# A change to a kernel

A Trainium2 kernel in raw Bass. Each change is traced through the code before it is run; then its result is given, and at the end why.

## The inputs

From the reference program:

~~~python
kernel_name = 'mk_adaln_d2_jaxref_r8_f3e6c4'
~~~

The reference program's inputs, by name, type and shape:

~~~text
L0_attn_x: float32 [1, 2048, 256]
L0_attn_Wq: float32 [256, 256]
L0_attn_Wk: float32 [256, 16]
L0_attn_Wv: float32 [256, 16]
L0_attn_Wo: float32 [256, 256]
L0_attn_bo: float32 [256]
L0_ffn_gate_weight: float32 [8, 256]
L0_ffn_wi: float32 [8, 256, 1024]
L0_ffn_wo: float32 [8, 1024, 256]
L0_c: float32 [1, 256]
L0_wmod: float32 [256, 1536]
L1_attn_W_in: float32 [256, 768]
L1_attn_b_in: float32 [768]
L1_attn_W_out: float32 [256, 256]
L1_attn_b_out: float32 [256]
L1_attn_gamma: float32 [256]
L1_attn_beta: float32 [256]
L1_ffn_gate_w: float32 [8, 256]
L1_ffn_w1: float32 [8, 512, 256]
L1_ffn_w2: float32 [8, 256, 512]
L1_ffn_w3: float32 [8, 512, 256]
L1_c: float32 [1, 256]
L1_wmod: float32 [256, 1536]
~~~

## The kernel

This version passes the check below. Parts that the changes do not touch are left out, as marked.

~~~python
import concourse.bass as bass
from concourse import mybir
from contextlib import ExitStack
FP = mybir.dt.float32
BF = mybir.dt.bfloat16
U32 = mybir.dt.uint32
ALU = mybir.AluOpType
ACT = mybir.ActivationFunctionType
AX = mybir.AxisListType
P = 128
T = 2048
D = 256
NT = T // P
KH = D // P
# ... lines 15 to 17 left out
QC = 512
NC = T // QC
TQ = QC // P
# ... lines 21 to 24 left out
E = 8
F0, CAP = 1024, 320
F1 = 512
BLK = 128
NB = (2 * T + E * (BLK - 1)) // BLK
# ... lines 30 to 51 left out
        last = nc.vector.bn_stats(k.stats[:, i, :], k.x[:, i, :])
    step(last)
    for i in tiles:
        last = nc.vector.bn_aggr(k.mv[:, i, :], k.stats[:, i, :])
# ... lines 56 to 60 left out
    last = nc.vector.bn_stats(k.stats[:, i, :], k.x[:, i, :])
# ... lines 62 to 76 left out
        last = nc.vector.tensor_scalar(k.h[:, i, :], k.x[:, i, :], k.mv[:, i, 0:1], k.rstd[:, i:i + 1],
                                       ALU.subtract, ALU.mult)
# ... lines 79 to 91 left out
        last = nc.scalar.activation(k.h[:, i, :], k.x[:, i, :], ACT.Identity, bias=k.nbias[:, i:i + 1],
                                    scale=k.rstd[:, i:i + 1])
# ... lines 94 to 101 left out
    for half in range(KH):
# ... lines 103 to 113 left out
RING = 3
# ... lines 115 to 181 left out
def phase_front(nc, k, a, sem, sb):
    groups, units, chunks, pairs, halves, start, upto, entries, NPRE, per_unit = front_schedule()
    at = {e: r for r, e in enumerate(entries)}
# ... lines 185 to 191 left out
    with ctx:
        sc = [ctx.enter_context(nc.psum_tensor(f"f_s{s}", [P, 2, QC], FP)) for s in range(2)]
        ring = [ctx.enter_context(nc.psum_tensor(f"f_r{s}", [P, QC], FP)) for s in range(RING)]
# ... lines 195 to 206 left out
        hT = k.h[:, 2 * TQ:4 * TQ, :].rearrange("p i d -> p (i d)").rearrange("p (s t n) -> p s t n", s=2, t=KH)
# ... lines 208 to 224 left out
        c_in, wmod_in = sem("f_c_in"), [sem(f"f_wmod_in{n}") for n in range(2)]
# ... lines 226 to 232 left out
        tp_done, hT_ready, pj_done, part_done = sem("f_tp_done"), sem("f_hT_ready"), sem("f_pj_done"), sem("f_part_done")
# ... lines 234 to 243 left out
        def bank(r):
# ... lines 245 to 248 left out
        def _(pe):
# ... lines 250 to 252 left out
            def turn(c):
                pe.wait_ge(xh_ready, c + 1)
                if c:
                    pe.wait_ge(hT_ready, 2 * c)
                for half in range(KH):
# ... lines 258 to 260 left out
                    last.then_inc(tp_done, 1)
            def project(c, j):
                pe.wait_ge(hT_ready, 2 * c + 2)
# ... lines 264 to 276 left out
            def vals(r, c):
                free(r)
                pe.wait_ge(hT_ready, 2 * c + 2)
# ... lines 280 to 284 left out
            def mod_rows(r, n):
                free(r)
                pe.wait_ge(wmod_in[1], 16)
                for t in range(KH):
                    last = nc.tensor.matmul(bank(r)[:, 0:D], silu_c[:, t, :], wmod[:, t, D * n:D * (n + 1)],
                                            start=(t == 0), stop=(t == KH - 1))
                last.then_inc(ring_done, 1)
# ... lines 292 to 308 left out
            def first_pass(r, n):
# ... lines 310 to 316 left out
                maxima_product(bank(r)[:, 0:w], s, hs, qt, ck, w).then_inc(ring_done, 1)
# ... lines 318 to 355 left out
            def values(u):
# ... lines 357 to 371 left out
            pe.wait_ge(wmod_in[0], 16)
# ... lines 373 to 426 left out
        def _(act):
# ... lines 428 to 432 left out
            def copy_turned(c):
                if c >= 2:
                    act.wait_ge(ring_done, at[("V", c - 2)] + 1)
                for half in range(KH):
                    act.wait_ge(tp_done, 2 * c + half + 1)
                    nc.scalar.activation(hT[:, c % 2, half, :], sc[0][:, half, :], ACT.Identity,
                                         bias=modcol[:, 0, half:half + 1], scale=modcol[:, 1, half:half + 1]).then_inc(hT_ready, 1)
            def piece(c, step, j):
# ... lines 441 to 444 left out
                else:
                    if c >= 2:
                        act.wait_ge(spilled[step], 16 * (c - 1))
                    nc.scalar.copy(parts[:, c % 2, step, j, :], pj[j]).then_inc(part_done, 1)
            def copy_mod(r, n):
                act.wait_ge(ring_done, r + 1)
                nc.scalar.copy(k.mod[:, 0, n, :], bank(r)[:, 0:D]).then_inc(ring_used[r % RING], 1)
            def copy_norm(r, i):
                act.wait_ge(ring_done, r + 1)
                nc.scalar.copy(onT[:, i % 2, :, :].rearrange("p t n -> p (t n)"),
                               bank(r)[:, 0:D]).then_inc(ring_used[r % RING], 1)
# ... lines 456 to 461 left out
            def copy_out(s):
# ... lines 463 to 465 left out
                nc.scalar.copy(oT[c][:, g, :], ot[:, :]).then_inc(o_copied, 1)
# ... lines 467 to 473 left out
            for c in range(NC):
# ... lines 475 to 478 left out
                if c < BY_DVE:
                    for j in range(2):
                        act.wait_ge(rest_done, 4 * c + j + 1)
                        nc.scalar.copy(parts[:, c % 2, 1, j, :], rest[:, j, :]).then_inc(part_done, 1)
# ... lines 483 to 510 left out
        def _(dve):
# ... lines 512 to 515 left out
            def normal(c):
                dve.wait_ge(rstd1_ready, c + 1)
                if c >= 2:
                    dve.wait_ge(tp_done, 2 * (c - 1))
# ... lines 520 to 524 left out
            def copy_v(r, c):
                dve.wait_ge(ring_done, r + 1)
                nc.vector.tensor_copy(vaug[:, TQ * c:TQ * (c + 1), 0:HD],
                                      bank(r)[:, 0:TQ * HD].rearrange("p (i d) -> p i d", d=HD)).then_inc(ring_used[r % RING], 1)
# ... lines 529 to 541 left out
            def maxima(r, n):
# ... lines 543 to 550 left out
                else:
                    nc.vector.reduce_max(mpart[:, s % 2, hs, t, ck:ck + 1], bank(r)[:, 0:w], AX.X).then_inc(ring_used[r % RING], 1)
# ... lines 553 to 566 left out
            def add_out(r, i):
                dve.wait_ge(ring_done, r + 1)
                dve.wait_ge(bias_added, i // TQ + 1)
                nc.vector.tensor_tensor(k.x[:, i, :], k.x[:, i, :], bank(r)[:, 0:D], ALU.add).then_inc(ring_used[r % RING], 1)
# ... lines 571 to 626 left out
        def _(sp):
# ... lines 628 to 632 left out
            sp.dma_start(wmod[:, :, 0:2 * D], wm[:, :, 0:2 * D]).then_inc(wmod_in[0], 16)
# ... lines 634 to 639 left out
            sp.dma_start(wmod[:, :, 2 * D:MODS * D], wm[:, :, 2 * D:MODS * D]).then_inc(wmod_in[1], 16)
# ... lines 641 to 673 left out
        def _(pool):
# ... lines 675 to 683 left out
            nc.gpsimd.tensor_scalar(minus[:, 0, :], k.ident[:, :], -1.0, None, ALU.mult).then_inc(minus_set, 1)
            for n in range(1, 3):
                nc.gpsimd.tensor_scalar(minus[:, n, :], k.ident[:, :], kpart[:, n:n + 1], None, ALU.mult).then_inc(minus_set, 1)
# ... lines 687 to 734 left out
def load_weights0(sp, k, a, e, s):
    sp.dma_start(k.wi[:, s, :, :], a.L0_ffn_wi[e, :, :].rearrange("(t p) n -> p t n", p=P)).then_inc(k.w_in0[s], 16)
# ... lines 737 to 748 stand in the diff
        sp.dma_start(raw[:, 1024 * m:1024 * (m + 1)].rearrange("p (f d) -> p f d", f=F1 // P),
                     w[e, :, :].rearrange("(f p) d -> p f d", p=P)).then_inc(k.raw_in[e], 16)
# ... lines 751 to 760 stand in the diff
        else:
            src = 2048 + F1 * (j % 2) + P * (2 * half + j // 2)
# ... lines 763 to 769 stand in the diff
        in_offset=bass.IndirectOffsetOnAxis(ap=k.tok_of[:, b:b + 1], axis=0)).then_inc(k.x_in1[b % 2], 16)
def load_mix(sp, k, a):
    def load(dst, src):
        sp.dma_start(dst, src).then_inc(k.mix_in, 16)
    load(k.w_in[:, :, :], a.L1_attn_W_in.rearrange("(t p) n -> p t n", p=P))
    load(k.b_kv[:, :], a.L1_attn_b_in[D:3 * D].partition_broadcast(P))
    load(k.rot_t[:, :, :, :], a.rot_t.rearrange("(i p) s n -> p i s n", p=P))
# ... lines 777 to 781 left out
SLOT_TILES = [(0, P), (P, P), (2 * P, CAP - 2 * P)]
NS0 = E * len(SLOT_TILES)
def gather_rows0(nc, k, e):
    s = e % 2
    for r, (r0, rn) in enumerate(SLOT_TILES):
        b = len(SLOT_TILES) * e + r
        nc.gpsimd.indirect_dma_start(
            out=k.rows0[0:rn, s, r, :], out_offset=None, in_=k.h_rows,
            in_offset=bass.IndirectOffsetOnAxis(ap=k.tok0[0:rn, b:b + 1], axis=0)).then_inc(k.rows0_in[s], 16)
def phase_router0(nc, k, a, sem):
    NST = len(SLOT_TILES)
    ctx = ExitStack()
    with ctx:
        def sb(name, shape, dt=FP):
            return ctx.enter_context(nc.sbuf_tensor("r0_" + name, shape, dt))
        def psum(name, shape):
# ... lines 798 to 805 stand in the diff
        iota_hi, iota_empty, tok1 = sb("iota_hi", [P, NT]), sb("iota_empty", [P, E, NST]), sb("tok1", [P, 1])
# ... lines 807 to 813 left out
        at_pos, at_blk = sb("at_pos", [P, NT, P], BF), sb("at_blk", [P, NT, NS0], BF)
        code = sb("code", [P, NT, 5, NS0], BF)
        w_part, w_left = sb("w_part", [P, 3, NT], BF), sb("w_left", [P, 2, NT])
        inv = sb("inv", [P, 5, E, NST])
        slot, taken, row = sb("slot", [P, E, NST]), sb("taken", [P, E, NST]), sb("row", [P, E, NST])
        wmod = k.flat1[:, 8192:11264].rearrange("p (t n) -> p t n", t=KH)
# ... lines 820 to 826 stand in the diff
        rows_done, mod_ready = sem("r0_rows_done"), sem("r0_mod_ready")
        block = ctx.enter_context(nc.Block())
        @block.sync
        def _(sp):
            with nc.allow_non_contiguous_dma(reason="2048 numbers, off the critical path"):
                for t in range(KH):
                    sp.dma_start(gT[:, t, :], a.L0_ffn_gate_weight[:, P * t:P * (t + 1)].rearrange("e p -> p e")).then_inc(gate_in, 16)
            load_weights0(sp, k, a, 0, 0)
            sp.dma_start(wmod[:, :, :], a.L1_wmod.rearrange("(t p) n -> p t n", p=P)).then_inc(wmod_in, 16)
# ... lines 836 to 846 left out
        @block.tensor
# ... lines 848 to 857 stand in the diff
                    last = nc.tensor.matmul(tp[n // 2][n % 2][:, :], k.mod[:, 1, GB, P * t:P * (t + 1)],
                                            wmod[:, t, QC * n:QC * (n + 1)], start=(t == 0), stop=(t == KH - 1))
                last.then_inc(rows_done, 1)
            pe.wait_ge(gate_in, 16 * KH)
            for q in range(NC):
                pe.wait_ge(h_ready, q + 1)
                if q >= 2:
                    pe.wait_ge(hT_ready, 2 * (q - 1))
                for last in transpose_quarter(nc, k, k.h, q, tp[q % 2]):
# ... lines 867 to 882 stand in the diff
            for i in range(NT):
                if i % (NT // 2) == 0:
                    pe.wait_ge(pos_ready, i // (NT // 2) + 1)
                last = invert(pinv[:, :, :, :].rearrange("p c e r -> p (c e r)"), 0, 2, i)
            last.then_inc(tok_done, 1)
            pe.wait_ge(code_ready, 1)
            for i in range(NT):
                last = invert(pinv_w[:, 0:3 * NS0], 2, 5, i)
            last.then_inc(weight_done, 1)
        @block.scalar
        def _(act):
            def turned(q):
# ... lines 895 to 908 stand in the diff
                act.wait_ge(rows_done, n + 1)
                nc.scalar.copy(k.mod[:, 1, 2 * n:2 * n + 2, :].rearrange("p m d -> p (m d)"),
                               tp[n // 2][n % 2][:, :]).then_inc(mod_ready, 1)
        @block.vector
        def _(dve):
# ... lines 914 to 923 left out
            dve.wait_ge(log_done, NC)
# ... lines 925 to 956 left out
            for half in range(2):
                some = slice(NT // 2 * half, NT // 2 * (half + 1))
                tt(at_pos[:, some, :], bcast(iota_pos[:, :], NT // 2), last_bcast(pos[:, some], P),
                   ALU.is_equal).then_inc(pos_ready, 1)
# ... lines 961 to 965 left out
            last.then_inc(code_ready, 1)
# ... lines 967 to 988 left out
        def _(pool):
# ... lines 990 to 993 left out
            numbers(iota_b[:, :], [[1, NS0]], 0, 0)
# ... lines 995 to 997 left out
            for r in range(NST - 1):
                numbers(iota_empty[:, :, r], [[2 * P, E]], T + P * r, 1)
# ... lines 1000 to 1007 stand in the diff
    NST = len(RT)
    ctx = ExitStack()
    with ctx:
        pt = [ctx.enter_context(nc.psum_tensor(f"p5_t{t}", [P, QC], FP)) for t in range(KH)]
        ph = [ctx.enter_context(nc.psum_tensor(f"p5_h{s}", [P, QC], FP)) for s in range(2)]
        pw = [ctx.enter_context(nc.psum_tensor(f"p5_w{s}", [P, QC], FP)) for s in range(2)]
        ring = pt + ph + pw
# ... lines 1015 to 1043 left out
        def _(pe):
            def transposes(i, s):
                e = 2 * i + s
                pe.wait_ge(k.rows0_in[s], i * 16 * NST + 16 * NST)
# ... lines 1048 to 1087 left out
            for n in range(IN_TAIL):
                if n % 6 == 0:
                    pe.wait_ge(k.raw_in[n // 6], 48)
                if n >= 6:
                    pe.wait_ge(k.w_dve if n % 2 else k.w_act, (n - 6) // 2 + 1)
                turn_half(nc, k, ring[n % 6], n).then_inc(k.w_done, 1)
        @block.scalar
        def _(act):
            nc.scalar.activation(unread[:, :], k.rstd[:, 0:1], ACT.Gelu).then_inc(gelu_done, 1)
            act.sem_inc(gelu_done, 1)
            with act.Fori(0, E // 2) as i:
                for s in range(2):
# ... lines 1100 to 1102 left out
                    nc.scalar.copy(rowsT[:, s, 1, :], pt[1][:, 0:CAP]).then_inc(rowsT_ready, 1)
# ... lines 1104 to 1106 left out
            for n in range(0, IN_TAIL, 2):
                act.wait_ge(k.w_done, n + 1)
                nc.scalar.copy(half_of(k, n), ring[n % 6][:, :]).then_inc(k.w_act, 1)
        @block.vector
        def _(dve):
# ... lines 1112 to 1125 left out
            for e in range(E):
                s = e % 2
                if e >= 2:
                    dve.wait_ge(stored[s], 16 * NST * (e // 2))
                for r, (r0, rn) in enumerate(RT):
                    b = NST * e + r
# ... lines 1132 to 1135 left out
            for n in range(1, IN_TAIL, 2):
                dve.wait_ge(k.w_done, n + 1)
# ... lines 1138 to 1143 stand in the diff
                    pool.wait_ge(t_done, e + 1)
                    gather_rows0(nc, k, e + 2)
                for r, (r0, rn) in enumerate(RT):
                    b = NST * e + r
# ... lines 1148 to 1152 left out
            for s in range(2):
                pool.wait_ge(stored[s], 16 * NST * (E // 2))
def phase_router1(nc, k, a, sem):
    ctx = ExitStack()
    with ctx:
        def sb(name, shape, dt=FP):
            return ctx.enter_context(nc.sbuf_tensor("r1_" + name, shape, dt))
        def psum(name, shape):
# ... lines 1161 to 1168 stand in the diff
        best, pri, rest = sb("best", [P, NT]), sb("pri", [P, NT, E]), sb("rest", [P, NT, E])
        desc, iota_b, iota_pos = sb("desc", [P, E]), sb("iota_b", [P, NB]), sb("iota_pos", [P, BLK])
        iota_end, iota_hi, tok1 = sb("iota_end", [P, NB]), sb("iota_hi", [P, 2 * NT]), sb("tok1", [P, 1])
# ... lines 1172 to 1175 left out
        pick, slot = sb("pick", [P, 2, NT, E]), sb("slot", [P, 2 * NT])
        slot_i, blk_of, pos = sb("slot_i", [P, 2 * NT], mybir.dt.int32), sb("blk_of", [P, 2 * NT]), sb("pos", [P, 2 * NT])
        code_of = sb("code_of", [P, 2, NT, 2, NB], BF)
        cmp_b, blk_e = sb("cmp_b", [P, NB, E]), sb("blk_e", [P, NB])
        inv = sb("inv", [P, NB])
# ... lines 1181 to 1189 stand in the diff
        def _(sp):
            with nc.allow_non_contiguous_dma(reason="2048 numbers, off the critical path"):
                for t in range(KH):
                    sp.dma_start(gT[:, t, :], a.L1_ffn_gate_w[:, P * t:P * (t + 1)].rearrange("e p -> p e")).then_inc(gate_in, 16)
# ... lines 1194 to 1200 left out
            sp.wait_ge(gate_in, 16 * KH)
        @block.tensor
# ... lines 1203 to 1215 stand in the diff
                if q >= 2:
                    pe.wait_ge(hT_ready, 2 * (q - 1))
                for last in transpose_quarter(nc, k, k.h, q, tp[q % 2]):
# ... lines 1219 to 1238 stand in the diff
                                            start=(j == 0 and i == 0), stop=(j == 1 and i == NT - 1))
            last.then_inc(inv_done, 1)
        @block.scalar
# ... lines 1242 to 1266 stand in the diff
            step = stepper(dve, k.dve_step, k.dve_steps)
            tt, ts, stt = nc.vector.tensor_tensor, nc.vector.tensor_scalar, nc.vector.scalar_tensor_tensor
# ... lines 1269 to 1275 left out
            dve.wait_ge(log_done, NC)
            step(nc.vector.tensor_copy(lg[:, :, :], plog[:, :, :]))
# ... lines 1278 to 1311 left out
            step(nc.vector.reduce_sum(slot[:, :], pick[:, :, :, :].rearrange("p j i e -> p (j i) e"), AX.X))
            step(nc.vector.tensor_copy(slot_i[:, :], slot[:, :]))
            step(ts(slot_i[:, :], slot_i[:, :], 7, None, ALU.arith_shift_right))
            step(nc.vector.tensor_copy(blk_of[:, :], slot_i[:, :]))
            step(stt(pos[:, :], blk_of[:, :], -float(BLK), slot[:, :], ALU.mult, ALU.add))
            step(tt(at_blk[:, :, :, :].rearrange("p j i b -> p (j i) b"), bcast(iota_b[:, :], 2 * NT),
                    last_bcast(blk_of[:, :], NB), ALU.is_equal))
            flat4 = "p j i b -> p (j i) b"
            step(ts(code_of[:, :, :, 0, :].rearrange(flat4), at_blk[:, :, :, :].rearrange(flat4), tok1[:, 0:1], None, ALU.mult))
            tt(code_of[:, :, :, 1, :].rearrange(flat4), at_blk[:, :, :, :].rearrange(flat4), last_bcast(iota_hi[:, :], NB),
# ... lines 1322 to 1328 stand in the diff
            step(nc.vector.tensor_copy(k.block_expert[:, :], blk_e[:, :]))
            dve.wait_ge(inv_done, 1)
            step(nc.vector.tensor_copy(inv[:, :], pinv[:, 0:NB]))
            step(stt(k.slot1[:, :], pinv[:, NB:2 * NB], float(P), inv[:, :], ALU.mult, ALU.add))
            ts(k.tok_of[:, :], k.slot1[:, :], -1.0, 0.0, ALU.add, ALU.max).then_inc(tok_ready, 1)
        @block.gpsimd
        def _(pool):
# ... lines 1336 to 1339 left out
            numbers(iota_b[:, :], [[1, NB]], 0, 0)
            numbers(iota_pos[:, :], [[1, BLK]], 0, 0)
            numbers(iota_end[:, :], [[BLK, NB]], 0, 0)
            numbers(iota_hi[:, :].rearrange("p (j i) -> p j i", j=2), [[0, 2], [1, NT]], 0, 0)
            numbers(tok1[:, :], [[0, 1]], 1, 1)
# ... lines 1345 to 1352 stand in the diff
        def sb(name, shape, dt=FP):
            return ctx.enter_context(nc.sbuf_tensor("m_" + name, shape, dt))
        def ps(name, shape):
            return ctx.enter_context(nc.psum_tensor("m_" + name, shape, FP))
# ... lines 1357 to 1365 stand in the diff
        w_in, w_out, b_kv, b_out, bq, rot_t = k.w_in, k.w_out, k.b_kv, k.b_out, k.bq, k.rot_t
# ... lines 1367 to 1370 left out
        b_part, b_rest = sb("b_part", [P, 2 * D], BF), sb("b_rest", [P, 2 * D])
        share = sb("share", [P, P], BF)
# ... lines 1373 to 1400 left out
        tp_done, xnT_ready = sem("m_tp_done"), sem("m_xnT_ready")
        k_done, v_done, vals_ready = sem("m_k_done"), sem("m_v_done"), sem("m_vals_ready")
# ... lines 1403 to 1412 left out
        def _(sp):
# ... lines 1414 to 1425 stand in the diff
            nc.gpsimd.memset(share[:, :], 1.0 / 64).then_inc(share_set, 1)
            pool.wait_ge(share_set, 1)
            nc.gpsimd.memset(share[64:P, :], 1.0 / 32).then_inc(share_set, 1)
# ... lines 1429 to 1434 left out
            def turn_products(i):
                pool.wait_ge(prod_ready, i + 1)
                nc.gpsimd.tensor_tensor(prods[:, i, 2:4, :], prods[:, i, 0::3, :], rot_t[:, i, :, :],
# ... lines 1438 to 1474 left out
        def _(dve):
# ... lines 1476 to 1489 left out
            def products(i):
                keys, values = pk[i % 2][:, :], vals[:, i % 2, :]
# ... lines 1492 to 1498 stand in the diff
                kp = keys[:, 0:R2].rearrange("p (n two) -> p n two", two=2)
                vp = values[:, 0:R2].rearrange("p (n two) -> p n two", two=2)
# ... lines 1501 to 1504 left out
            step(nc.vector.tensor_copy(b_part[:, :], b_kv[:, :]))
            step(tt(b_rest[64:P, :], b_kv[64:P, :], b_part[64:P, :], ALU.subtract))
            step(nc.vector.tensor_copy(b_part[64:P, :], b_rest[64:P, :]))
            step(tt(b_rest[96:P, :], b_rest[96:P, :], b_part[96:P, :], ALU.subtract))
            nc.vector.tensor_copy(b_part[96:P, :], b_rest[96:P, :]).then_inc(bpart_ready, 1)
# ... lines 1510 to 1575 left out
            dve.wait_ge(rstd3_ready, NC)
        @block.scalar
# ... lines 1578 to 1584 stand in the diff
                ln_normal(nc, act, inner, q, bias2_ready, normal_h)
            def turned(q):
                for half in range(KH):
                    act.wait_ge(tp_done, 2 * q + half + 1)
                    nc.scalar.activation(xnT[:, half, QC * q:QC * (q + 1)], tp[half][:, :], ACT.Identity,
                                         bias=k.beta[:, half:half + 1], scale=k.gamma[:, half:half + 1]).then_inc(xnT_ready, 1)
            def squares(i):
                for s in range(2):
# ... lines 1593 to 1595 left out
                    else:
                        act.wait_ge(vals_ready, i + 1)
# ... lines 1598 to 1603 left out
            nc.scalar.copy(wqT[:, :, :].rearrange("p t n -> p (t n)"), pwc[:, :]).then_inc(wqT_ready, 1)
# ... lines 1605 to 1609 left out
            for n in range(AT_START - 2, AT_START):
                keep_half(n)
            nested(0)
            turned(0)
            outer(3)
            nested(1)
            for q in range(NC):
                squares(TQ * q)
                squares(TQ * q + 1)
                if q + 1 < NC:
                    turned(q + 1)
                squares(TQ * q + 2)
# ... lines 1622 to 1631 stand in the diff
            pe.wait_ge(weights_in, 16 * MIX_LOADS)
            for m in range(KH):
                for t in range(KH):
                    last = nc.tensor.transpose(pwc[:, D * m + P * t:D * m + P * (t + 1)],
                                               w_in[:, t, P * m:P * (m + 1)], k.ident[:, :])
            last.then_inc(q_done, 1)
            for n in range(IN_TAIL, AT_START):
                if n % 6 == 0:
                    pe.wait_ge(k.raw_in[n // 6], 48)
                if n >= IN_TAIL + 2:
                    pe.wait_ge(k.w_act, n - 1 - BY_DVE0)
                turn_half(nc, k, ring[n % 2], n).then_inc(k.w_done, 1)
            def turn(q):
# ... lines 1645 to 1647 left out
                for last in transpose_quarter(nc, k, xn, q, tp):
                    last.then_inc(tp_done, 1)
            def keys_values(i):
                pe.wait_ge(xnT_ready, 2 * (i // TQ) + 2)
# ... lines 1652 to 1660 stand in the diff
                pe.wait_ge(trig_ready, TQ * (q + 1))
                pe.wait_ge(w_ready, q + 1)
                pe.wait_ge(k.w_act, AT_START - BY_DVE0)
                for j in range(TQ):
                    last = nc.tensor.matmul(pA[32 * j:32 * (j + 1), :], w_tok[:, TQ * q + j, :],
# ... lines 1666 to 1672 left out
            for q in range(NC):
# ... lines 1674 to 1678 left out
                if q >= 2:
                    sum_products(q - 2)
# ... lines 1681 to 1690 stand in the diff
                    last = nc.tensor.matmul(pwc[:, D * t:D * (t + 1)], wqT[:, m, P * t:P * (t + 1)], w_sc[:, m, :],
                                            start=(m == 0), stop=(m == KH - 1))
            last.then_inc(wc_done, 1)
# ... lines 1694 to 1699 stand in the diff
            for i in range(NT):
                if i >= 2:
                    pe.wait_ge(y_used, i - 1)
                for t in range(KH):
# ... lines 1704 to 1715 stand in the diff
    with ctx:
# ... lines 1717 to 1719 left out
        py = [ctx.enter_context(nc.psum_tensor(f"e1_y{s}", [P, D], FP)) for s in range(2)]
        pw = ctx.enter_context(nc.psum_tensor("e1_w", [P, 3, NB], FP))
        w_row = ctx.enter_context(nc.sbuf_tensor("w_row", [P, NB], FP))
        w_part = ctx.enter_context(nc.sbuf_tensor("w_part", [P, NB], FP))
        w_done = sem("e1_w_done")
        written = sem("e1_written")
        xb, x_in = k.xb, k.x_in1
        def small(name, shape, dt=FP):
            return ctx.enter_context(nc.sbuf_tensor("e1_" + name, shape, dt))
# ... lines 1729 to 1756 left out
        def _(pe):
# ... lines 1758 to 1797 left out
            def slot_weights():
# ... lines 1799 to 1804 left out
                last.then_inc(w_done, 1)
# ... lines 1806 to 1818 left out
        def _(act):
            def rows(i, s):
                b = 2 * i + s
                act.wait_ge(t_done, b + 1)
                nc.scalar.copy(xT[:, s, :, :], px[:, :, :]).then_inc(xT_ready, 1)
# ... lines 1824 to 1829 left out
            def gate_weights(i, s):
                e = act.value_load(k.block_expert[0:1, bass.ds(2 * i + s, 1)], min_val=0, max_val=E - 1)
                nc.scalar.copy(wg[:, s, :], k.w1T[:, e, 0, :]).then_inc(wg_ready, 1)
# ... lines 1833 to 1850 left out
        def _(dve):
# ... lines 1852 to 1896 left out
            def slot_weights():
                dve.wait_ge(w_done, 1)
# ... lines 1899 to 1927 left out
        def _(pool):
# ... lines 1929 to 1935 left out
                    out=k.sum1, out_offset=bass.IndirectOffsetOnAxis(ap=k.row_of[:, b:b + 1], axis=0),
                    in_=y[:, s, :], in_offset=None, compute_op=ALU.add).then_inc(stored[s], 16)
            for b in range(NB + 4):
                if 2 <= b < NB:
                    pool.wait_ge(t_done, b - 1)
                    gather_row1(nc, k, b)
                if b >= 4:
                    scatter(b - 4, b % 2)
            pool.wait_ge(stored[0], 16 * (PAIRS + 1))
# ... lines 1945 to 1971 left out
    a.rot_t = aps["rot_t"]
    return a
def build(nc, a, out, upto=99):
    ctx = ExitStack()
    with ctx:
        def sem(name):
            return ctx.enter_context(nc.semaphore(name))
# ... lines 1979 to 1982 left out
        def sbuf(stack, name, shape, dt=FP):
            return stack.enter_context(nc.sbuf_tensor("k_" + name, shape, dt))
# ... lines 1985 to 2002 left out
        k.ident = sbuf(ctx, "ident", [P, P])
        k.ident_bf = sbuf(ctx, "ident_bf", [P, P], BF)
        k.maskq = sbuf(ctx, "maskq", [P, P], BF)
        k.before = sbuf(ctx, "before", [P, P], BF)
# ... lines 2007 to 2014 left out
        k.flat1 = k.w1T[:, :, :, :].rearrange("p e m n -> p (e m n)")
        k.rot_t = sbuf(ctx, "rot_t", [P, NT, 2, 2 * ROT])
        k.raw_in = [sem(f"raw_in{e}") for e in range(E)]
        k.w_done, k.w_act, k.w_dve = sem("w_done"), sem("w_act"), sem("w_dve")
        mixer = ExitStack()
        k.w_in = sbuf(mixer, "w_in", [P, KH, 3 * D])
# ... lines 2021 to 2096 left out
~~~

## The check

Each version is built for the chip and then run in the instruction-level simulator with its race detector on. The run must end, and the outputs must be finite and agree with the reference within bounds. A version can fail by a data race, a semaphore race, a deadlock, NaN or inf, wrong values, a read of memory that it has not written, or a refusal by the build. The simulator fills memory that was never written with NaN and refuses most reads of bytes that still belong to an earlier tile.

## Change 1, to the kernel above

~~~diff
--- before.py
+++ after.py
@@ -737,12 +737,12 @@
     sp.dma_start(k.wo_e[:, s, :, :], a.L0_ffn_wo[e, :, :].rearrange("(t p) n -> p t n", p=P)).then_inc(k.w_in0[s], 16)
 MIX_LOADS = 8
 HALVES = 6 * E
+TURNED = [0, 1, 2, 3, 5, 4, 6, 7]
 def raw_of(k, e):
-    if e < 4:
-        return k.flat1[:, 3072 * (4 + e):3072 * (5 + e)]
-    if e in (5, 6):
-        return k.flat1[:, 3072 * (e + 1):3072 * (e + 2)]
-    return k.rot_t[:, :, :, :].rearrange("p i s n -> p (i s n)")[:, 0:3072]
+    if e in (4, 7):
+        return k.rot_t[:, :, :, :].rearrange("p i s n -> p (i s n)")[:, 0:3072]
+    slot = {0: 4, 1: 5, 2: 6, 3: 7, 5: 4, 6: 7}[e]
+    return k.flat1[:, 3072 * slot:3072 * (slot + 1)]
 def load_raw(sp, k, a, e):
     raw = raw_of(k, e)
     for m, w in enumerate((a.L1_ffn_w1, a.L1_ffn_w3)):
@@ -751,10 +751,10 @@
     sp.dma_start(raw[:, 2048:3072].rearrange("p (t f) -> p t f", t=KH),
                  a.L1_ffn_w2[e, :, :].rearrange("(t p) f -> p t f", p=P)).then_inc(k.raw_in[e], 16)
 def half_of(k, n):
-    return k.flat1[:, 512 * n:512 * (n + 1)]
+    at = 6 * TURNED[n // 6] + n % 6
+    return k.flat1[:, 512 * at:512 * (at + 1)]
 def turn_half(nc, k, bank, n):
-    e, m, half = n // 6, n // 2 % 3, n % 2
-    raw = raw_of(k, e)
+    raw, m, half = raw_of(k, TURNED[n // 6]), n // 2 % 3, n % 2
     for j in range(4):
         if m < 2:
             src = 1024 * m + D * j + P * half
@@ -763,7 +763,7 @@
         last = nc.tensor.transpose(bank[:, P * j:P * (j + 1)], raw[:, src:src + P], k.ident[:, :])
     return last
 BY_DVE0 = 6
-IN_TAIL, AT_START, REST = 12, 24, 40
+IN_TAIL, AT_START, IN_SUMS, IN_MIX = 12, 24, 30, 36
 def gather_row1(nc, k, b):
     nc.gpsimd.indirect_dma_start(
         out=k.xb[:, b % 2, :], out_offset=None, in_=k.h_rows,
@@ -798,8 +798,10 @@
             return ctx.enter_context(nc.psum_tensor("r0_" + name, shape, FP))
         tp = [[psum(f"tp{s}{t}", [P, QC]) for t in range(KH)] for s in range(2)]
         plog, prank, ptot = psum("plog", [P, NT, E]), psum("prank", [P, NT, E]), psum("ptot", [P, NT, E])
-        pinv, pinv_w = psum("pinv", [P, 2, E, NST]), tp[1][1]
-        gT = sb("gT", [P, KH, E])
+        plT = psum("plT", [P, QC])
+        pinv = plT[:, 0:2 * NS0].rearrange("p (c e r) -> p c e r", c=2, e=E)
+        pinv_w = tp[1][1]
+        gT, lT = sb("gT", [P, KH, E]), sb("lT", [P, 2, QC])
         hT = k.flat1[:, 12288:14336].rearrange("p (s t n) -> p s t n", s=2, t=KH)
         logits, best, diff = sb("logits", [P, NT, E]), sb("best", [P, NT]), sb("diff", [P, NT, E])
         desc, iota_pos, iota_b = sb("desc", [P, E]), sb("iota_pos", [P, P]), sb("iota_b", [P, NS0])
@@ -820,7 +822,7 @@
         gate_in, wmod_in, kept_x, kept_h = sem("r0_gate_in"), sem("r0_wmod_in"), sem("r0_kept_x"), sem("r0_kept_h")
         bias_ready, norm_ready, h_ready = sem("r0_bias_ready"), sem("r0_norm_ready"), sem("r0_h_ready")
         tp_done, hT_ready = sem("r0_tp_done"), sem("r0_hT_ready")
-        log_done = sem("r0_log_done")
+        lT_done, lT_ready, log_done = sem("r0_lT_done"), sem("r0_lT_ready"), sem("r0_log_done")
         iota_ready, chosen_ready, diff_ready, exp_done = sem("r0_iota_ready"), sem("r0_chosen_ready"), sem("r0_diff_ready"), sem("r0_exp_done")
         rank_done, pos_ready, code_ready = sem("r0_rank_done"), sem("r0_pos_ready"), sem("r0_code_ready")
         tok_done, weight_done, tok_ready = sem("r0_tok_done"), sem("r0_weight_done"), sem("r0_tok_ready")
@@ -848,10 +850,17 @@
         def _(pe):
             def logits(q):
                 pe.wait_ge(hT_ready, 2 * q + 2)
+                if q >= 1:
+                    pe.wait_ge(lT_ready, q)
+                for t in range(KH):
+                    last = nc.tensor.matmul(plT[0:E, :], gT[:, t, :], hT[:, q % 2, t, :],
+                                            start=(t == 0), stop=(t == KH - 1))
+                last.then_inc(lT_done, 1)
+            def turn_logits(q):
+                pe.wait_ge(lT_ready, q + 1)
                 for i in range(TQ):
-                    for t in range(KH):
-                        last = nc.tensor.matmul(plog[:, TQ * q + i, :], hT[:, q % 2, t, P * i:P * (i + 1)], gT[:, t, :],
-                                                start=(t == 0), stop=(t == KH - 1))
+                    last = nc.tensor.transpose(plog[:, TQ * q + i, :], lT[0:E, q % 2, P * i:P * (i + 1)],
+                                               k.ident[0:E, 0:E])
                 last.then_inc(log_done, 1)
             def mod_rows(n):
                 for t in range(KH):
@@ -867,16 +876,19 @@
                     last.then_inc(tp_done, 1)
                 if q >= 1:
                     logits(q - 1)
+                if q >= 2:
+                    turn_logits(q - 2)
             logits(NC - 1)
-            pe.wait_ge(wmod_in, 16)
-            mod_rows(0)
+            turn_logits(NC - 2)
+            turn_logits(NC - 1)
             pe.wait_ge(chosen_ready, 1)
             rhs = chosen[:, :, :].rearrange("p i e -> p (i e)")
             nc.tensor.matmul(prank[:, :, :].rearrange("p i e -> p (i e)"), k.before[:, :], rhs, start=True, stop=True)
             nc.tensor.matmul(ptot[:, :, :].rearrange("p i e -> p (i e)"), k.ones_bf[:, :], rhs,
                              start=True, stop=True).then_inc(rank_done, 1)
-            mod_rows(1)
-            mod_rows(2)
+            pe.wait_ge(wmod_in, 16)
+            for n in range(3):
+                mod_rows(n)
             def invert(out, c0, c1, i):
                 return nc.tensor.matmul(out, at_pos[:, i, :], code[:, i, c0:c1, :].rearrange("p c b -> p (c b)"),
                                         start=(i == 0), stop=(i == NT - 1))
@@ -895,14 +907,21 @@
                 for half in range(KH):
                     act.wait_ge(tp_done, 2 * q + half + 1)
                     if half == 0 and q >= 2:
-                        act.wait_ge(log_done, q - 1)
+                        act.wait_ge(lT_done, q - 1)
                     nc.scalar.copy(hT[:, q % 2, half, :], tp[q % 2][half][:, :]).then_inc(hT_ready, 1)
+            def copy_logits(q):
+                act.wait_ge(lT_done, q + 1)
+                if q >= 2:
+                    act.wait_ge(log_done, q - 1)
+                nc.scalar.copy(lT[0:E, q % 2, :], plT[0:E, :]).then_inc(lT_ready, 1)
             for q in range(3):
                 ln_normal(nc, act, k, q, bias_ready, norm_ready)
             turned(0)
             ln_normal(nc, act, k, 3, bias_ready, norm_ready)
             for q in range(1, NC):
                 turned(q)
+                copy_logits(q - 1)
+            copy_logits(NC - 1)
             act.wait_ge(diff_ready, 1)
             nc.scalar.activation(ex[:, :, :], diff[:, :, :], ACT.Exp).then_inc(exp_done, 1)
             for n in range(3):
@@ -1000,8 +1019,7 @@
             numbers(iota_empty[:, :, NST - 1], [[P, E]], 2 * (T + 2 * P * E), 1)
             pool.wait_ge(kept_h, 16 * NC)
             pool.wait_ge(tok_ready, 1)
-            for e in range(2):
-                gather_rows0(nc, k, e)
+            gather_rows0(nc, k, 0)
 def phase_experts0(nc, k, a, sem):
     NI = F0 // P
     RT = SLOT_TILES
@@ -1138,6 +1156,7 @@
                 nc.vector.tensor_copy(half_of(k, n), ring[n % 6][:, :]).then_inc(k.w_dve, 1)
         @block.gpsimd
         def _(pool):
+            gather_rows0(nc, k, 1)
             for e in range(E):
                 s = e % 2
                 if e + 2 < E:
@@ -1161,8 +1180,10 @@
             return ctx.enter_context(nc.psum_tensor("r1_" + name, shape, FP))
         tp = [[psum(f"tp{s}{t}", [P, QC]) for t in range(KH)] for s in range(2)]
         plog, prt = psum("plog", [P, NT, E]), psum("prt", [P, 2, NT * E])
-        pinv, pw = psum("pinv", [P, QC]), psum("pw", [P, QC])
-        ring = [pinv, pw]
+        plT, pw = psum("plT", [P, QC]), psum("pw", [P, QC])
+        pinv = plT
+        ring = [pw, tp[0][0], tp[0][1], tp[1][0]]
+        lT = sb("lT", [P, 2, QC])
         gT = sb("gT", [P, KH, E])
         hT = k.hT1[:, :].rearrange("p (s t n) -> p s t n", s=2, t=KH)
         lg, top, oh, at_blk = k.lg, k.top, k.oh, k.at_blk
@@ -1181,9 +1202,11 @@
         gate_in, kept_h = sem("r1_gate_in"), sem("r1_kept_h")
         bias_ready, norm_ready, h_ready = sem("r1_bias_ready"), sem("r1_norm_ready"), sem("r1_h_ready")
         tp_done, hT_ready, log_done = sem("r1_tp_done"), sem("r1_hT_ready"), sem("r1_log_done")
+        lT_done, lT_ready = sem("r1_lT_done"), sem("r1_lT_ready")
         iota_ready, chosen_ready, rank_done = sem("r1_iota_ready"), sem("r1_chosen_ready"), sem("r1_rank_done")
         delta_ready, exp_done = sem("r1_delta_ready"), sem("r1_exp_done")
-        code_ready, pos_ready = sem("r1_code_ready"), sem("r1_pos_ready")
+        code_ready = sem("r1_code_ready")
+        pos_ready = [sem(f"r1_pos_ready{j}") for j in range(2)]
         inv_done, tok_ready = sem("r1_inv_done"), sem("r1_tok_ready")
         block = ctx.enter_context(nc.Block())
         @block.sync
@@ -1203,13 +1226,18 @@
         def _(pe):
             def logits(q):
                 pe.wait_ge(hT_ready, 2 * q + 2)
+                if q >= 1:
+                    pe.wait_ge(lT_ready, q)
+                for t in range(KH):
+                    last = nc.tensor.matmul(plT[0:E, :], gT[:, t, :], hT[:, q % 2, t, :],
+                                            start=(t == 0), stop=(t == KH - 1))
+                last.then_inc(lT_done, 1)
+            def turn_logits(q):
+                pe.wait_ge(lT_ready, q + 1)
                 for i in range(TQ):
-                    for t in range(KH):
-                        last = nc.tensor.matmul(plog[:, TQ * q + i, :], hT[:, q % 2, t, P * i:P * (i + 1)], gT[:, t, :],
-                                                start=(t == 0), stop=(t == KH - 1))
+                    last = nc.tensor.transpose(plog[:, TQ * q + i, :], lT[0:E, q % 2, P * i:P * (i + 1)],
+                                               k.ident[0:E, 0:E])
                 last.then_inc(log_done, 1)
-            for n in range(REST, REST + 2):
-                turn_half(nc, k, ring[n % 2], n).then_inc(k.w_done, 1)
             pe.wait_ge(gate_in, 16 * KH)
             for q in range(NC):
                 pe.wait_ge(h_ready, q + 1)
@@ -1219,20 +1247,26 @@
                     last.then_inc(tp_done, 1)
                 if q >= 1:
                     logits(q - 1)
+                if q >= 2:
+                    turn_logits(q - 2)
             logits(NC - 1)
+            turn_logits(NC - 2)
+            turn_logits(NC - 1)
             pe.wait_ge(chosen_ready, 1)
             rhs = chosen[:, :, :].rearrange("p i e -> p (i e)")
             nc.tensor.matmul(prt[:, 0, :], k.before[:, :], rhs, start=True, stop=True)
             nc.tensor.matmul(prt[:, 1, :], k.ones_bf[:, :], rhs, start=True, stop=True).then_inc(rank_done, 1)
-            for n in range(REST + 2, HALVES):
-                if n == 6 * (E - 1):
-                    pe.wait_ge(k.raw_in[E - 1], 48)
-                pe.wait_ge(k.w_act, n - 1 - BY_DVE0)
-                turn_half(nc, k, ring[n % 2], n).then_inc(k.w_done, 1)
-            pe.wait_ge(k.w_act, HALVES - BY_DVE0)
+            pe.wait_ge(hT_ready, 2 * NC)
+            for n in range(IN_MIX, HALVES):
+                if n % 6 == 0:
+                    pe.wait_ge(k.raw_in[TURNED[n // 6]], 48)
+                if n >= IN_MIX + 4:
+                    pe.wait_ge(k.w_act, n - 3 - BY_DVE0)
+                turn_half(nc, k, ring[n % 4], n).then_inc(k.w_done, 1)
+            pe.wait_ge(lT_ready, NC)
             pe.wait_ge(code_ready, 1)
             for j in range(2):
-                pe.wait_ge(pos_ready, j + 1)
+                pe.wait_ge(pos_ready[j], 1)
                 for i in range(NT):
                     last = nc.tensor.matmul(pinv[:, 0:2 * NB], k.at_pos[:, j, i, :],
                                             code_of[:, j, i, :, :].rearrange("p s b -> p (s b)"),
@@ -1242,25 +1276,29 @@
         def _(act):
             def keep_half(n):
                 act.wait_ge(k.w_done, n + 1)
-                nc.scalar.copy(half_of(k, n), ring[n % 2][:, :]).then_inc(k.w_act, 1)
+                nc.scalar.copy(half_of(k, n), ring[n % 4][:, :]).then_inc(k.w_act, 1)
             def turned(q):
                 for half in range(KH):
                     act.wait_ge(tp_done, 2 * q + half + 1)
                     if half == 0 and q >= 2:
-                        act.wait_ge(log_done, q - 1)
+                        act.wait_ge(lT_done, q - 1)
                     nc.scalar.copy(hT[:, q % 2, half, :], tp[q % 2][half][:, :]).then_inc(hT_ready, 1)
+            def copy_logits(q):
+                act.wait_ge(lT_done, q + 1)
+                if q >= 2:
+                    act.wait_ge(log_done, q - 1)
+                nc.scalar.copy(lT[0:E, q % 2, :], plT[0:E, :]).then_inc(lT_ready, 1)
             for q in range(3):
                 ln_normal(nc, act, k, q, bias_ready, norm_ready)
             turned(0)
             ln_normal(nc, act, k, 3, bias_ready, norm_ready)
-            turned(1)
-            for n in range(REST, REST + 2):
-                keep_half(n)
-            turned(2)
-            turned(3)
+            for q in range(1, NC):
+                turned(q)
+                copy_logits(q - 1)
+            copy_logits(NC - 1)
             act.wait_ge(delta_ready, 1)
             nc.scalar.activation(k.ex[:, :, :, :], pick[:, :, :, :], ACT.Exp).then_inc(exp_done, 1)
-            for n in range(REST + 2, HALVES):
+            for n in range(IN_MIX, HALVES):
                 keep_half(n)
         @block.vector
         def _(dve):
@@ -1322,7 +1360,7 @@
                ALU.mult).then_inc(code_ready, 1)
             for j in range(2):
                 tt(k.at_pos[:, j, :, :], bcast(iota_pos[:, :], NT), last_bcast(pos[:, NT * j:NT * (j + 1)], BLK),
-                   ALU.is_equal).then_inc(pos_ready, 1)
+                   ALU.is_equal).then_inc(pos_ready[j], 1)
             step(tt(cmp_b[:, :, :], bcast(ends[:, :], NB), last_bcast(iota_end[:, :], E), ALU.is_le))
             step(nc.vector.reduce_sum(blk_e[:, :], cmp_b[:, :, :], AX.X))
             step(nc.vector.tensor_scalar_min(blk_e[:, :], blk_e[:, :], float(E - 1)))
@@ -1345,8 +1383,7 @@
             numbers(k.iota_empty[:, :], [[0, NB]], T, 1)
             pool.wait_ge(kept_h, 16 * NC)
             pool.wait_ge(tok_ready, 1)
-            for b in range(2):
-                gather_row1(nc, k, b)
+            gather_row1(nc, k, 0)
 def phase_mix(nc, k, a, sem):
     ctx = ExitStack()
     with ctx:
@@ -1357,9 +1394,9 @@
         R2 = 2 * ROT
         tp = [ps(f"tp{t}", [P, QC]) for t in range(KH)]
         pk = [ps(f"k{s}", [P, D]) for s in range(2)]
-        pv = [ps(f"v{s}", [P, D]) for s in range(2)]
+        pv = [ps(f"v{s}", [P, QC]) for s in range(2)]
         pA, pw = ps("pA", [P, 4 * R2]), ps("pw", [P, QC])
-        ring = [pA, pw]
+        ring, ring2 = [pA, pw], [pw, pv[0], pv[1]]
         pwc, pbc, pAt = tp[0], tp[1][:, 0:D], tp[1][:, D:D + KH]
         xn = k.flat1[:, 12288:16384].rearrange("p (i d) -> p i d", i=NT)
         xnT = sb("xnT", [P, KH, T])
@@ -1414,12 +1451,13 @@
             xv = k.sum0[0:T, :].rearrange("(i p) d -> p i d", p=P)
             for q in range(NC):
                 sp.dma_start(quarter(k.x, q), xv[:, TQ * q:TQ * (q + 1), :]).then_inc(x_in[q], 16)
+            sp.wait_ge(tp_done, KH * NC)
+            load_raw(sp, k, a, 5)
             sp.wait_ge(trig_ready, NT)
             load_raw(sp, k, a, 4)
             sp.wait_ge(A_done, 1)
-            load_raw(sp, k, a, 5)
             load_raw(sp, k, a, 6)
-            sp.wait_ge(k.w_done, 30)
+            sp.wait_ge(k.w_done, IN_MIX)
             load_raw(sp, k, a, 7)
         @block.gpsimd
         def _(pool):
@@ -1492,7 +1530,7 @@
                 dve.wait_ge(v_done, i + 1)
                 if i >= 2:
                     dve.wait_ge(norm_ready, 2 * (i - 1))
-                nc.vector.tensor_copy(values, pv[i % 2][:, :]).then_inc(vals_ready, 1)
+                nc.vector.tensor_copy(values, pv[i % 2][:, 0:D]).then_inc(vals_ready, 1)
                 dve.wait_ge(vals_ready, i + 1)
                 dve.wait_ge(norm_ready, 2 * i + 1)
                 tt(prods[:, i, 0:2, :].rearrange("p s d -> p (s d)"), keys, values, ALU.mult)
@@ -1578,7 +1616,8 @@
         def _(act):
             def keep_half(n):
                 act.wait_ge(k.w_done, n + 1)
-                nc.scalar.copy(half_of(k, n), ring[n % 2][:, :]).then_inc(k.w_act, 1)
+                bank = ring[n % 2] if n < AT_START else ring2[n % 3]
+                nc.scalar.copy(half_of(k, n), bank[:, :]).then_inc(k.w_act, 1)
             def outer(q):
                 ln_normal(nc, act, k, q, bias_ready, normal_x)
             def nested(q):
@@ -1622,10 +1661,12 @@
                 if q + 2 < NC:
                     nested(q + 2)
                 squares(TQ * q + 3)
+            for n in range(AT_START, IN_SUMS):
+                keep_half(n)
             act.wait_ge(A_ready, 1)
             act.wait_ge(wout_ready, 3)
             nc.scalar.activation(w_sc[:, 1, :], w_out[:, 1, :], ACT.Copy, scale=A[:, 1:2]).then_inc(wsc_ready, 1)
-            for n in range(AT_START, REST):
+            for n in range(IN_SUMS, IN_MIX):
                 keep_half(n)
         @block.tensor
         def _(pe):
@@ -1652,9 +1693,9 @@
                 for out, n, used, done in ((pv, 2, vals_ready, v_done), (pk, 1, prod_ready, k_done)):
                     if i >= 2:
                         pe.wait_ge(used, i - 1)
-                    nc.tensor.matmul(out[i % 2][:, :], share[:, :], b_part[:, D * (n - 1):D * n], start=True, stop=False)
+                    nc.tensor.matmul(out[i % 2][:, 0:D], share[:, :], b_part[:, D * (n - 1):D * n], start=True, stop=False)
                     for t in range(KH):
-                        last = nc.tensor.matmul(out[i % 2][:, :], xnT[:, t, P * i:P * (i + 1)], w_in[:, t, D * n:D * (n + 1)],
+                        last = nc.tensor.matmul(out[i % 2][:, 0:D], xnT[:, t, P * i:P * (i + 1)], w_in[:, t, D * n:D * (n + 1)],
                                                 start=False, stop=(t == KH - 1))
                     last.then_inc(done, 1)
             def sum_products(q):
@@ -1681,10 +1722,21 @@
                 keys_values(TQ * q + 3)
             sum_products(NC - 2)
             sum_products(NC - 1).then_inc(A_done, 1)
+            def turn_weights(n):
+                if n % 6 == 0:
+                    pe.wait_ge(k.raw_in[TURNED[n // 6]], 48)
+                if n >= AT_START + 3:
+                    pe.wait_ge(k.w_act, n - 2 - BY_DVE0)
+                turn_half(nc, k, ring2[n % 3], n).then_inc(k.w_done, 1)
+            pe.wait_ge(vals_ready, NT)
+            for n in range(AT_START, IN_SUMS):
+                turn_weights(n)
             pe.wait_ge(Arow_ready, 1)
             for t in range(KH):
                 last = nc.tensor.matmul(pAt[:, t:t + 1], A_rows[:, P * t:P * (t + 1)], ones[:, :], start=True, stop=True)
             last.then_inc(A_done, 1)
+            for n in range(IN_SUMS, IN_SUMS + 3):
+                turn_weights(n)
             pe.wait_ge(wsc_ready, 2)
             for t in range(KH):
                 for m in range(KH):
@@ -1694,6 +1746,8 @@
             for m in range(KH):
                 last = nc.tensor.matmul(pbc, bq_rep[:, m, :], w_sc[:, m, :], start=(m == 0), stop=(m == KH - 1))
             last.then_inc(wc_done, 1)
+            for n in range(IN_SUMS + 3, IN_MIX):
+                turn_weights(n)
             pe.wait_ge(wc_ready, 1)
             pe.wait_ge(prod_ready, NT)
             pe.wait_ge(norm_ready, 2 * NT)
@@ -1704,12 +1758,6 @@
                     last = nc.tensor.matmul(pk[i % 2][:, :], xnT[:, t, P * i:P * (i + 1)], w_c[:, t, :],
                                             start=(t == 0), stop=(t == KH - 1))
                 last.then_inc(y_done, 1)
-                n = AT_START + i
-                if n % 6 == 0:
-                    pe.wait_ge(k.raw_in[n // 6], 48)
-                if i >= 2:
-                    pe.wait_ge(k.w_act, n - 1 - BY_DVE0)
-                turn_half(nc, k, ring[n % 2], n).then_inc(k.w_done, 1)
 def phase_experts1(nc, k, a, sem, out):
     FT = F1 // P
     ctx = ExitStack()
~~~

### Trace

1. Hunks in order.
- `raw_of`, `half_of`, `turn_half`: new order `TURNED = [0,1,2,3,5,4,6,7]`. Raw 5 goes to slot 4 of `flat1`, raw 6 to slot 7, raw 4 and 7 to `rot_t`.
- Constants: `IN_SUMS` 30 and `IN_MIX` 36 replace `REST` 40.
- Router0: bank `plT` replaces `pinv`. New SBUF `lT` and semaphores `lT_done`, `lT_ready`. Logits are formed as [8,512] and then transposed. `mod_rows` move later.
- Router0 pool gathers e=0 only. Experts0 pool gathers e=1 first.
- Router1: the same `plT`/`lT` scheme, a ring of four banks, halves 36..47, and `pos_ready` split in two.
- Router1 pool: `for b in range(2): gather_row1` becomes `gather_row1(nc, k, 0)`.
- Mix: `pv` widened to whole banks, `ring2` of three banks, raw loads reordered, halves 24..35 moved. No hunk reaches the body of `phase_experts1`.

2. Raw and turned slots, 3072 columns each. Does a half overwrite raw data still needed?
- n=24..29 reads raw 5 in slot 4 (12288..15360) and writes slot 5 (15360..18432). Raw 1 was turned at n=6..11.
- n=30..35 reads `rot_t` and writes slot 4. `keep_half(30)` waits `w_done` 31, past the last read of raw 5.
- n=36..41 reads slot 7 and writes slot 6. n=42..47 reads `rot_t` and writes slot 7, after raw 6 is read.
- `xn` lies in 12288..16384. `load_raw(5)` follows `sp.wait_ge(tp_done, KH * NC)`, that is 8, when all its transposes are complete.
- Raw 7 follows `w_done` 36, after half 35 has read raw 4.
- Raw 6 follows `A_done` 1, which PE issues after halves 18..23 have read raw 3.

No overlap survives.

3. Router0 logits, run by hand.
- PE: transposes 0; transposes 1, logits(0); transposes 2, logits(1) with `lT_ready` 1, turn_logits(0); transposes 3, logits(2) with `lT_ready` 2, turn_logits(1); logits(3) with 3; turn(2) with 3; turn(3) with 4.
- ACT: turned(0), turned(1), copy(0) on `lT_done` 1; turned(2) on `lT_done` 1, copy(1) on 2; turned(3) on `lT_done` 2, copy(2) on `lT_done` 3 and `log_done` 1; copy(3) on 4 and 2.

Each wait is fed by an earlier step on the other side, so there is no cycle. `hT` slot 0 is rewritten only after logits(0). `lT` slot 0 is rewritten only after turn_logits(0).

4. Are the operands legal? The matmul has lhsT [128,8], moving [128,512] and out [8,512] fp32, which is one whole bank. The Trainium skill (PSUM) allows 512 fp32 columns per matmul. The transpose reads `lT[0:E, ...]`, which ACT wrote, with an 8×8 identity, and gives [128,8]. Banks named: tp 4, plog, prank, ptot, plT, that is 8. `lT` adds 4 KiB per partition; the total cannot be formed from the printed lines.

5. Can `pinv` on `plT` collide with ACT's read? PE passed `lT_ready` 4 in turn_logits(3) before `invert`. The later `mod_rows` use tp00, tp01 and tp10, whose data was copied by `hT_ready` 8 in logits(3). `pinv_w` is tp11, copied too.

6. Gather of e=1. `rows0_in[1]` gets its first 16·3 = 48 from experts0's new first line, and PE waits `i*16*NST + 16*NST` = 48 at i=0. The pool's `t_done` waits come after that gather. Fed.

7. Router1 ring.
- n=36..39 takes pw, tp00, tp01, tp10 after `hT_ready` 8.
- n=40 waits `w_act` 31. After `keep_half(n)` the count is n−5, so 31 means half 36 is copied, which is the same bank.
- n=47 waits 38, meaning half 43.
- `pinv` starts after `lT_ready` 4.
- `pos_ready[j]` gets one increment each, and each is waited at 1.

Counts agree.

8. Mix ring.
- n=24, 25, 26 use pw, pv0, pv1. `vals_ready` 16 frees both `pv` banks, and `k.w_act` 18 in the sums means half 23 has left pw.
- n=27 waits 19, which is half 24. n=35 waits 27, which is half 32.
- ACT keeps 24..29 before `A_ready`. PE turns 24..29 before `Arow_ready`, then 30..32 needs 24 at most (half 29).
- n=33 needs half 30, kept after the `w_sc` activation, which `wsc_ready` also requires.

No cycle appears. Named banks: tp 2, pk 2, pv 2, pA, pw, at most 8.

9. Router1's gather. It formerly issued b=0 and b=1, giving `x_in1[0]` and `x_in1[1]` 16 each. Now only b=0 is issued. Who fetches block 1? The experts1 pool prints:

`for b in range(NB + 4):`
`if 2 <= b < NB:`
`pool.wait_ge(t_done, b - 1)`
`gather_row1(nc, k, b)`

NB = (4096 + 8·127)//128 = 39.
- b=0 and b=1: no gather.
- b=2: waits `t_done` 1 and gathers block 2 into slot 0.
- b=3: waits `t_done` 2, the turning of block 1.

The experts0 counterpart received `gather_rows0(nc, k, 1)`; experts1 received nothing.

10. Could an unseen line of experts1 already gather block 1? Lines 1929 to 1935 are left out and unchanged. The starting kernel issued b=1 in router1, so another issue there would fetch it twice. The printed hunks add none.

11. Consequence. PE's wait on `x_in1` for the second block lies in left-out lines, but `gather_row1` increments only `k.x_in1[b % 2]`, so that is the semaphore the transposes must wait on. For block 1 it stays 0. PE cannot finish block 1, and `t_done` stays 1. The pool holds at `t_done` 2 for b=3, whose gather would be the next increment of `x_in1[1]`. PE waits for the pool and the pool for PE. `rows` on ACT also waits `t_done` 2.

12. Weighing. The router, mix and slot changes close on their waits. The lost gather of block 1 is certain on every schedule and stops experts1 at its second block. Were PE not to wait, unwritten `xb` would be read instead, which is far less likely. The forecast is a hang in experts1; the remaining doubt is the unseen lines and the SBUF space for `lT`.

Verdict before the run: it deadlocks (chance of passing: 5 in 100).

### Result

The version deadlocked.

~~~text
DeadlockException: Deadlock detected!
simulate(): machine quiescent with 6 timeline(s) still parked — deadlock:
  Core 0: PE waits for PL, PL waits for PE.
  The program has branches, so an instruction said to be still to come may never run.
  Core 0: PE is stuck at I-13387 (EventSemaphore, just before kernel.py:1814): x_in1_1 (Sem194) is 0 and must be >= 16. PL I-15100 (DMACopy, kernel.py:768) would add 16, but comes 1 instruction after I-15099, where PL is stuck; 17 more instructions would add to it.
  Core 0: PL is stuck at I-15099 (RegisterMove, just before kernel.py:768): e1_t_done (Sem221) is 1 and must be >= 2. PE I-13389 (Matmult, kernel.py:1814) would add 1, but comes 2 instructions after I-13387, where PE is stuck; 5 more instructions would add to it.
  Core 0: DVE is stuck at I-14162 (EventSemaphore, just before kernel.py:1906): e1_silu_ready (Sem225) is 1 and must be >= 2. ACT I-13945 (Activation, kernel.py:1877) would add 1, but comes 6 instructions after I-13927, where ACT is stuck; 5 more instructions would add to it.
  Core 0: SP is stuck at I-15085 (EventSemaphore, just before kernel.py:1973): e1_stored0 (Sem229) is 0 and must be >= 320. PL I-15109 (DMACopy, kernel.py:1983) would add 16, but comes 6 instructions after I-15099, where PL is stuck; 19 more instructions would add to it.
  Core 0: ACT is stuck at I-13927 (TensorCopy, kernel.py:1871): e1_t_done (Sem221) is 1 and must be >= 2. PE I-13389 (Matmult, kernel.py:1814) would add 1, but comes 2 instructions after I-13387, where PE is stuck; 5 more instructions would add to it.
~~~

## Trying a fix

Steps 9 and 11 found this fault. PE's stop on `x_in1_1` at 0 against 16 is the lost gather of block 1; PL's stop on `e1_t_done` at 1 against 2 is the wait for b=3. The repair issues block 1 before the experts1 loop.

~~~diff
--- before.py
+++ after.py
@@ -1984,4 +1984,5 @@
                     out=k.sum1, out_offset=bass.IndirectOffsetOnAxis(ap=k.row_of[:, b:b + 1], axis=0),
                     in_=y[:, s, :], in_offset=None, compute_op=ALU.add).then_inc(stored[s], 16)
+            gather_row1(nc, k, 1)
             for b in range(NB + 4):
                 if 2 <= b < NB:
~~~

The new gather waits for nothing in its loop and gives `x_in1[1]` its first 16, so PE can turn block 1 and raise `t_done` to 2 for b=3. `tok_ready` and `kept_h` were already awaited in router1. Each block is again fetched once. The remaining risks are wrong values in experts1 beyond its first block, which never ran, and a left-out line that touches `xb`; both look small. Chance of passing: 90 in 100.

The patched version passed the check.

The pass confirms that the missing gather of block 1 was the fault and that no later one hid behind it in the simulator; the patched version was not run on a chip. The patch cures the fault: block 1 is loaded once, with no added wait. Router1 still gathers block 0 alone, so no part of the change is given up. The experts0 pool already has its matching line, `gather_rows0(nc, k, 1)`.

## Why change 1 failed

The rule comes from the code and the message: a wait needs an increment that can be reached. Before the change, router1's `for b in range(2)` supplied the two blocks that the experts1 loop skips with `if 2 <= b < NB:`. The same program on a chip would hang; the Trainium skill (debugging hangs) names an unsatisfiable set of semaphore waits as a cause. Not run on a chip.

The trace in hindsight. Steps 9 and 11 decided it, and both hold. Recounted: NB = (4096 + 1016)//128 = 39, since 39·128 = 4992 and 40·128 = 5120 exceeds 5112. The fault does not depend on that number. The message's 1 + 17 further increments for `x_in1_1` (blocks 3 to 37, odd) and 1 + 19 for `e1_stored0` (blocks 0 to 38, even) agree with 39.

Step 10 and PE's wait in step 11 rested on left-out lines; the message settles both. The doubt over space for `lT` is settled as far as the build goes, since the version ran. The patched version, with the same router and mix changes, shows no fault there in the simulator.

To carry over. When a prefetch loop in one phase is shortened, check, block by block, that each dropped item is still issued somewhere, and that its issue does not itself depend on the wait for that item.
